# A change to a kernel

A Trainium2 kernel in Tile for eight cores. Each change is traced through the code before it is run; then its result is given, and at the end why.

## The inputs

From the reference program:

~~~python
kernel_name = 'mk_sandwich_d1_jaxref_r4_d56d23'
~~~

The reference program's inputs, by name, type and shape, before any split over the cores:

~~~text
L0_attn_x: bfloat16 [4, 1024, 512]
L0_attn_Wq: bfloat16 [512, 512]
L0_attn_Wk: bfloat16 [512, 128]
L0_attn_Wv: bfloat16 [512, 128]
L0_attn_Wo: bfloat16 [512, 512]
L0_ffn_gate_w: bfloat16 [64, 512]
L0_ffn_gate_up_proj: bfloat16 [64, 512, 384]
L0_ffn_down_proj: bfloat16 [64, 192, 512]
L0_ffn_shared_gate_w: bfloat16 [384, 512]
L0_ffn_shared_up_w: bfloat16 [384, 512]
L0_ffn_shared_down_w: bfloat16 [512, 384]
~~~

## The kernel

This version passes the check below. Parts that the changes do not touch are left out, as marked.

~~~python
import numpy as np
import concourse.bass as bass
import concourse.tile as tile
from concourse import mybir
from concourse.kernels.custom_comms.mesh import tile_mesh_allgather_device, tile_mesh_alltoall_device
G = [list(range(8))]
W8 = ("core_a", "core_b", "hbm")
BF = mybir.dt.bfloat16
F32 = mybir.dt.float32
I32 = mybir.dt.int32
U32 = mybir.dt.uint32
ALU = mybir.AluOpType
ACTF = mybir.ActivationFunctionType
AX = mybir.AxisListType
NB, S, D, E, CAP, I_, SI = 4, 1024, 512, 64, 128, 192, 384
# ... lines 16 to 27 left out
def _tables():
    import ml_dtypes
    bf = ml_dtypes.bfloat16
    inv = 1.0 / 10000.0 ** (np.arange(8, dtype=np.float32) / 8)
# ... lines 32 to 38 left out
    ident = np.eye(128, dtype=np.float32)
    tri = (np.arange(128)[:, None] <= np.arange(128)[None, :]).astype(np.float32)
# ... lines 41 to 44 left out
    selb = np.zeros((128, 8, 128), np.float32)
# ... lines 46 to 49 left out
    diag = np.zeros((128, 8, 8), np.float32)
# ... lines 51 to 55 left out
    iota1 = np.tile(np.arange(128, dtype=np.float32)[None] + 1, (128, 1))
    neg = (tri - 1.0) * 65536.0
    big = np.concatenate([ident, tri, rep, hsel, neg, selb.reshape(128, -1), diag.reshape(128, -1), iota16, lt8, iota1],
                         1).astype(bf)
    small = np.zeros((128, 40), np.float32)
    small[:, 0] = np.arange(128)
    small[:, 1] = T + 128 + np.arange(128)
    small[:, 8:40] = (np.arange(32) + 1)[None]
    return rope.astype(bf), big, small
def kernel(tc: tile.TileContext, ins: dict, outs: list) -> None:
    nc = tc.nc
    x, wq, wk, wv = (ins["L0_attn_" + k] for k in ("x", "Wq", "Wk", "Wv"))
# ... lines 68 to 74 stand in the diff
    small_d = nc.inline_tensor(small_np, name="small_tab")
    with (
        tc.sbuf_pool(name="const", bufs=1) as cp,
        tc.sbuf_pool(name="work", bufs=2) as wp,
        tc.sbuf_pool(name="ptile", bufs=5) as pp,
        tc.psum_pool(name="psS", bufs=2) as psS,
        tc.psum_pool(name="psA", bufs=1) as psA,
        tc.psum_pool(name="psM", bufs=3) as psM,
        tc.tile_pool(name="dram", bufs=1, space=bass.MemoryType.DRAM) as dp,
    ):
# ... lines 85 to 94 left out
        ident, tri, rep = big[:, 0:128], big[:, 128:256], big[0:32, 256:384]
        hsel = big[:, 384:388]
        neg = big[:, 388:516]
        selb = big[:, 516:516 + 1024].rearrange("p (b s) -> p b s", b=8)
        diag = big[:, 1540:1540 + 64]
        iota16 = big[:, 1604:1620]
        lt8 = big[:, 1620:1684].rearrange("p (e f) -> p e f", e=8)
        iota1 = big[:, 1684:1812]
# ... lines 103 to 110 left out
        mhalf = cp.tile([128, 4], F32, name="mhalf")
# ... lines 112 to 119 left out
        nc.gpsimd.tensor_copy(wb[:, :, 0:16], wks[:])
        nc.gpsimd.tensor_copy(wb[:, :, 16:32:2], wks[:, :, 1:16:2])
        nc.gpsimd.tensor_copy(wb[:, :, 17:32:2], wks[:, :, 0:16:2])
        xtab = dp.tile([T + 128, D], BF, name="xtab")
# ... lines 124 to 150 stand in the diff
                nc.tensor.transpose(ps[:, k, :], src[:, 128 * k:128 * k + 128], ident)
            o = wp.tile([128, 4, 128], BF, name=name, bufs=bufs)
            nc.vector.tensor_copy(o[:], ps[:])
            return o
        state = [dict() for _ in range(NB)]
        mv0 = cp.tile([128, NB, 2], F32, name="mv0")
# ... lines 157 to 177 left out
        small = cp.tile([128, 40], F32, name="small")
        wos = cp.tile([128, 4, D], BF, name="wos")
        gws = cp.tile([64, D], BF, name="gws")
        sgs = [pp.tile([128, D], BF, name=f"sg{c}", tag="xg", bufs=10) for c in range(3)]
        sus = [pp.tile([128, D], BF, name=f"su{c}", tag="xg", bufs=10) for c in range(3)]
        sds = [pp.tile([128, SI], BF, name=f"sd{c}", tag="xg", bufs=10) for c in range(4)]
# ... lines 184 to 218 left out
        sgT = cp.tile([128, 4, SI], BF, name="sgT")
        suT = cp.tile([128, 4, SI], BF, name="suT")
# ... lines 221 to 227 left out
        def wT_up(src, dst, k):
            ps = misc([128, 3, 128], BF)
            for c in range(3):
                nc.tensor.transpose(ps[:, c, :], src[c][:, 128 * k:128 * k + 128], ident)
            nc.vector.tensor_copy(dst[:, k, :], ps[:].rearrange("p c t -> p (c t)"))
        def wT_down(k):
            ps = misc([128, 4, 128], BF)
            for c in range(4):
                nc.tensor.transpose(ps[:, c, :], sds[c][:, 128 * k:128 * k + 128], ident)
            nc.vector.tensor_copy(sdT[:, k, :], ps[:].rearrange("p c t -> p (c t)"))
        def qkv_units(b):
            st = state[b]
            st["qp"] = wp.tile([128, S], BF, name="qp")
            st["kb"] = wp.tile([48, S], BF, name="kb")
            st["kp"] = wp.tile([128, S], BF, name="kp")
# ... lines 243 to 254 left out
                    nc.vector.tensor_tensor(st["kb"][:, sl], pb[:], ropk[:, sl], ALU.mult)
# ... lines 256 to 265 left out
                    nc.vector.tensor_tensor(st["qp"][:, sl], ps[:], rope[:, sl], ALU.mult)
            def krep(n):
                sl = slice(512 * n, 512 * n + 512)
                pk = misc([128, 512], F32)
                nc.tensor.matmul(pk[:], rep, st["kb"][0:32, sl], start=True, stop=True)
                nc.vector.tensor_scalar(st["kp"][:, sl], pk[:], 1.0, 0.0, ALU.mult, ALU.max,
                                        accum_out=st["km"][:, n:n + 1])
            def vrow(n):
                pv = misc([128, 4, 16], F32)
                for j in range(4):
                    jj = 4 * n + j
                    nc.tensor.matmul(pv[:, j, :], st["kb"][32:48, 128 * jj:128 * jj + 128], ident[32:48, 32:48],
                                     start=True, stop=True)
                nc.vector.tensor_copy(vps[b][:, 4 * n:4 * n + 4, 0:16], pv[:])
            def bound():
                qp, kp, km = st["qp"], st["kp"], st["km"]
                ex = wp.tile([128, 5], F32, name="exb")
# ... lines 283 to 291 left out
            def flag():
# ... lines 293 to 296 left out
                fl = wp.tile([1, 1], I32, name="fl")
                nc.vector.tensor_scalar(fl[:], fx[:], 4.0 * MAX_SCORE, None, ALU.is_gt)
                st["fl"] = fl
            units = []
            for n in range(2):
                for hf in range(2):
# ... lines 303 to 310 stand in the diff
                js = [0, 1, 2, 3] if J == 0 else [4, 0, 5, 1, 6, 2, 7, 3]
                for n, j in enumerate(js):
                    steps.append((b, J, j, n == 0, n == len(js) - 1))
        accs = {}
        def s_exp(b, J, j, first, last):
            st = state[b]
            qp, kp = st["qp"], st["kp"]
            qo = 128 * max(0, j - 4 * J)
            pts = []
            for hp in range(2):
                sp = psS.tile([128, 2, 512], F32, name="sp", tag="sp")
                for hh in range(2):
                    h = 2 * hp + hh
                    hs = slice(32 * h, 32 * h + 32)
                    nc.tensor.matmul(sp[:, hh, qo:512], kp[hs, 128 * j:128 * j + 128],
                                     qp[hs, 512 * J + qo:512 * J + 512], start=True, stop=(j < 4 * J),
                                     skip_group_check=True)
                if j >= 4 * J:
                    for hh in range(2):
                        nc.tensor.matmul(sp[:, hh, qo:qo + 128], ident, neg, start=False, stop=True,
                                         skip_group_check=True)
                pt = pp.tile([128, 2, 512], BF, name="pt", bufs=5)
                nc.scalar.activation(pt[:, :, qo:512], sp[:, :, qo:512], ACTF.Exp, scale=0.25)
                pts.append(pt)
            return pts, qo
        def pv_step(b, J, j, first, last, pts, qo):
            if first:
                accs[(b, J)] = psA.tile([128, 512], F32, name="acc", tag="acc")
            acc = accs[(b, J)]
            for h in range(4):
                nc.tensor.matmul(acc[32 * h:32 * h + 32, qo:512], vps[b][:, j, :], pts[h // 2][:, h % 2, qo:512],
                                 start=first, stop=last, skip_group_check=True)
            if last:
# ... lines 344 to 346 left out
        def exact_attention(b):
            st = state[b]
            qp, kp, on = st["qp"], st["kp"], st["on"]
            fl = nc.values_load(st["fl"][0:1, 0:1], min_val=0, max_val=1)
            with tc.If(fl > 0):
                sc = wp.tile([128, 2, 1024], F32, name="sc", tag="b8", bufs=4)
# ... lines 353 to 358 left out
                with tc.For_i(0, 8) as i:
                    nc.vector.tensor_scalar(bias, kcol, qi[:], -1.0e30, ALU.is_gt, ALU.mult)
                    for h in range(4):
                        qh = pb[:, 3, 128 * h:128 * h + 128]
                        nc.vector.tensor_scalar(qh, qp[:, bass.ds(i * 128, 128)], hsel[:, h:h + 1], None, ALU.mult)
                        sp = psS.tile([128, 2, 512], F32, name="sx", tag="sp")
# ... lines 365 to 382 left out
        def norm_out(b, J):
            st = state[b]
            if "on" not in st:
                st["on"] = wp.tile([128, 8, 4, 16], BF, name="on")
            on, asb = st["on"], st["asb"]
            ps = misc([128, 4, 4, 32], F32)
            for i in range(4):
                nc.tensor.matmul(ps[:, i].rearrange("p h d -> p (h d)"), asb[:, 128 * i:128 * i + 128], ident,
                                 start=True, stop=True)
            rc = wp.tile([128, 4, 4, 1], F32, name="rc")
            nc.vector.reciprocal(rc[:], ps[:, :, :, 16:17])
            nc.vector.tensor_tensor(on[:, 4 * J:4 * J + 4], ps[:, :, :, 0:16],
                                    rc[:].to_broadcast([128, 4, 4, 16]), ALU.mult)
            if J == 1:
                exact_attention(b)
                of = wp.tile([128, 8, 64], BF, name="of")
                tile_mesh_alltoall_device(tc, of[:], on[:].rearrange("p i h d -> p i (h d)"), replica_groups=G)
                st["of"] = of
        mws = cp.tile([128, NB, 8, 16], BF, name="mws")
        def post_units(b):
            st = state[b]
            def u1():
                st["oT"] = transpose4(st["of"][:].rearrange("p r f -> p (r f)"), "oT")
            def u2():
# ... lines 407 to 419 stand in the diff
            def u4():
                xn2 = wp.tile([128, D], BF, name="xn2")
                nc.vector.tensor_scalar(xn2[:], st["z"][:], st["mv2"][:, 0:1], st["r2"][:], ALU.subtract, ALU.mult)
                st["xn2"] = xn2
                if b == NB - 1:
                    st["xa"] = wp.tile([128, 8, D], BF, name="xa", tag="b8", bufs=4)
                    dst = st["xa"][:]
# ... lines 427 to 433 stand in the diff
                pg = misc([128, E], F32)
                for k in range(4):
                    nc.tensor.matmul(pg[:], st["x2T"][:, k, :], gwT[:, k, :], start=(k == 0), stop=(k == 3))
                lg = wp.tile([128, E + 2], F32, name="lg")
# ... lines 438 to 446 left out
                mw = wp.tile([128, 8, 16], BF, name="mw")
                lrv = lr[:, 0:E].rearrange("p (r e) -> p r e", r=8)
                nc.vector.tensor_scalar(mw[:, :, 0:8], lrv, 1.0e38, None, ALU.is_ge)
                ex = wp.tile([128, E], F32, name="ex")
                es = wp.tile([128, 1], F32, name="es")
                nc.scalar.activation(ex[:], lg[:, 0:E], ACTF.Exp, bias=nm[:], accum_out=es[:])
                st["mw"], st["ex"], st["es"] = mw, ex, es
            def u6():
                mw = st["mw"]
                rs = wp.tile([128, 1], F32, name="rs")
# ... lines 457 to 464 stand in the diff
                st["pgt"] = misc([128, 3, 128], F32)
                for c in range(3):
                    for k in range(4):
                        nc.tensor.matmul(st["pgt"][:, c, :], sgT[:, k, 128 * c:128 * c + 128], st["x2T"][:, k, :],
# ... lines 469 to 472 left out
            def s2():
                put = misc([128, 3, 128], F32)
                for c in range(3):
                    for k in range(4):
                        nc.tensor.matmul(put[:, c, :], suT[:, k, 128 * c:128 * c + 128], st["x2T"][:, k, :],
                                         start=(k == 0), stop=(k == 3))
                tg = wp.tile([128, 3, 128], F32, name="tg", bufs=1)
                nc.vector.scalar_tensor_tensor(tg[:], st["th"][:], 1.0, st["pgt"][:], ALU.add, ALU.mult)
# ... lines 481 to 487 stand in the diff
            M = mws[:, b]
            big_eng = nc.vector if tail else nc.gpsimd
            def r1():
                C = misc([128, 8, 8], F32)
                nc.tensor.matmul(C[:], tri, M[:, :, 0:8], start=True, stop=False, skip_group_check=True)
# ... lines 493 to 499 left out
                pos = wp.tile([128, 8, 8], I32, name="pos")
# ... lines 501 to 516 left out
            def r2a():
# ... lines 518 to 522 left out
            def r2():
                HI, hl = st["HI"], st["hl"]
                LO = wp.tile([128, 64, 8], BF, name="LO")
                nc.vector.tensor_tensor(LO[:], hl[:, 1].unsqueeze(2).to_broadcast([128, 64, 8]),
                                      iota16[:, 0:8].unsqueeze(1).to_broadcast([128, 64, 8]), ALU.is_equal)
                LV = wp.tile([128, 8, 3, 8, 8], BF, name="LV", bufs=3)
                LOt = LO[:].rearrange("p (t e) b -> p t (e b)", t=8)
                big_eng.tensor_tensor(LV[:, :, 0].rearrange("p t e b -> p t (e b)"), LOt,
                                      small[:, 8 + 8 * b:16 + 8 * b].unsqueeze(2).to_broadcast([128, 8, 64]), ALU.mult)
                nc.vector.tensor_scalar(LV[:, :, 1].rearrange("p t e b -> p t (e b)"), LOt, small[:, 0:1], None, ALU.mult)
# ... lines 533 to 566 stand in the diff
                xg = pp.tile([128, D], BF, name="xg", tag="xg", bufs=10)
# ... lines 568 to 574 stand in the diff
                    gu[e] = psS.tile([96, 4, 128], F32, name="gu", tag="sp")
                for c in (2 * half, 2 * half + 1):
                    for k in range(4):
                        nc.tensor.matmul(gu[e][:, c, :], gus[:, wid(e), k, 96 * c:96 * c + 96], xT(e, k),
                                         start=(k == 0), stop=(k == 3))
                if half == 0:
                    th = wp.tile([96, 2, 128], F32, name="eth")
                    nc.scalar.activation(th[:], gu[e][:, 0:2, :], ACTF.Tanh, scale=0.5)
                    hd[e] = th
            def hidden(e):
                tg = wp.tile([96, 2, 128], F32, name="etg")
                nc.vector.scalar_tensor_tensor(tg[:], hd[e][:], 1.0, gu[e][:, 0:2, :], ALU.add, ALU.mult)
                h = wp.tile([96, 2, 128], BF, name="ehd")
                nc.vector.tensor_tensor(h[:], tg[:], gu[e][:, 2:4, :], ALU.mult)
                hd[e] = h
            def down(e):
                po = psA.tile([128, 512], F32, name="po", tag="acc")
                for c in range(2):
                    nc.tensor.matmul(po[:], hd[e][:, c, :], dns[:, wid(e), c, :], start=(c == 0), stop=(c == 1))
# ... lines 594 to 610 stand in the diff
            ms = msum[0]
            c1 = misc([128, 8], F32)
            nc.tensor.matmul(c1[:], ones[:], ms[:], start=True, stop=True)
            act = wp.tile([128, 8], F32, name="act", bufs=1)
            nc.vector.tensor_scalar(act[:], c1[:], CAP - 0.5, None, ALU.is_lt)
# ... lines 616 to 620 left out
            ia = wp.tile([128, 8], F32, name="iam", bufs=1)
            nc.vector.tensor_scalar(ia[:], iota16[:, 0:8], 100.0, None, ALU.subtract)
            P = cp.tile([128, 8, 8], BF, name="P")
            nc.vector.tensor_tensor(P[:], rk[:].unsqueeze(1).to_broadcast([128, 8, 8]),
                                    ia[:].unsqueeze(2).to_broadcast([128, 8, 8]), ALU.is_equal)
            ids = cp.tile([128, 9], I32, name="ids")
            with nc.allow_low_precision("one-hot sums of small integers"):
                nc.vector.tensor_tensor(t64[:], P[:], iota16[:, 0:8].unsqueeze(1).to_broadcast([128, 8, 8]), ALU.mult)
                nc.vector.tensor_reduce(ids[:, 0:8], t64[:], AX.X, ALU.add)
                nc.vector.tensor_reduce(ids[:, 8:9], act[:], AX.X, ALU.add)
                nc.vector.tensor_tensor(t64[:], P[:], ms[:].unsqueeze(1).to_broadcast([128, 8, 8]), ALU.mult)
# ... lines 632 to 641 stand in the diff
            tm = wp.tile([128, 16, 4, 8], BF, name="tm", bufs=1)
            nc.vector.tensor_tensor(tm[:], M.rearrange("p t (v e) -> p (t v) e", v=2).unsqueeze(2).to_broadcast([128, 16, 4, 8]),
                                    ae["P"][:, gs, :].unsqueeze(1).to_broadcast([128, 16, 4, 8]), ALU.mult)
            mr = wp.tile([128, 8, 2, 4], BF, name="mr2", bufs=1)
            with nc.allow_low_precision("one-hot selection is exact"):
                nc.vector.tensor_reduce(mr[:].rearrange("p t v a -> p (t v) a"), tm[:], AX.X, ALU.add)
            C = misc([128, 8, 4], F32)
            nc.tensor.matmul(C[:], ones[:], ae["msr"][:, gs].unsqueeze(1).to_broadcast([128, 8, 4]),
                             start=True, stop=False, skip_group_check=True)
            nc.tensor.matmul(C[:], tri, mr[:, :, 0, :], start=False, stop=False, skip_group_check=True)
            for t in range(7):
                nc.tensor.matmul(C[:, t + 1:8, :], ones[:], mr[:, t:t + 1, 0, :].to_broadcast([128, 7 - t, 4]),
                                 start=False, stop=(t == 6), skip_group_check=True)
# ... lines 655 to 729 stand in the diff
            pr = st["pr"]
            ps = misc([128, 512], F32)
            for k in range(3):
# ... lines 733 to 848 stand in the diff
            final(3)
            final(2)
~~~

## The check

Each version is built for the chip and then run in the instruction-level simulator with its race detector on. The run must end, and the outputs must be finite and agree with the reference within bounds. A version can fail by a data race, a semaphore race, a deadlock, NaN or inf, wrong values, a read of memory that it has not written, or a refusal by the build. The simulator fills memory that was never written with NaN and refuses most reads of bytes that still belong to an earlier tile. Tile gives a tile its slot at its first write; tiles of one tag take their slots in the order in which the code first writes them, while other ready work may be reordered; a deadlock over slots is found when the kernel is built. The race detector takes semaphore waits and drains, with what follows from them, as order. Queue order serves between TensorE's matmuls and transposes, except in the row-tile case below; on another engine it does not order a compute instruction's write after an earlier compute instruction's read, whatever the distance. It also counts as data races, when nothing orders them, two engines on one PSUM bank and 32-partition quadrant, reads included; two matmuls from different row tiles of one tiling mode into one bank and quadrant; and two Pool instructions in which different Q7 cores both read or both write the same 16 partitions, the cores being counted from each operand's start partition. A wait on an engine's compute instruction covers its earlier compute instructions. Most reads of SBUF or PSUM bytes last written under another tensor's name are refused, padding included.

## Change 1, to the kernel above

~~~diff
--- before.py
+++ after.py
@@ -68,7 +68,6 @@
     wo = ins["L0_attn_Wo"]
     gw, gup, dwn = ins["L0_ffn_gate_w"], ins["L0_ffn_gate_up_proj"], ins["L0_ffn_down_proj"]
     sg, su, sd = ins["L0_ffn_shared_gate_w"], ins["L0_ffn_shared_up_w"], ins["L0_ffn_shared_down_w"]
-    out = outs[0][:, :, :].rearrange("b (r p) d -> b p r d", p=128)
     rope_np, big_np, small_np = _tables()
     rope_d = nc.inline_tensor(rope_np, name="rope_tab")
     big_d = nc.inline_tensor(big_np, name="big_tab")
@@ -124,27 +123,18 @@
         ptab = dp.tile([T + 128, D], BF, name="ptab")
         def misc(shape, dt):
             return psM.tile(shape, dt, name="m", tag="m")
-        def rstd(var, name, pool):
+        def rstd(var, name):
             r = wp.tile([128, 1], F32, name=name)
             ve = wp.tile([128, 1], F32, name=name + "e")
             nc.vector.tensor_scalar(ve[:], var, EPS, None, ALU.add)
-            if pool:
-                nc.gpsimd.tensor_tensor(r[:], ve[:], mhalf[:, 0:1], ALU.pow)
-                return r
-            q = wp.tile([128, 1], F32, name=name + "q")
-            nc.vector.tensor_scalar(q[:].bitcast(I32), ve[:].bitcast(I32), 1, None, ALU.arith_shift_right)
-            nc.vector.tensor_scalar(r[:].bitcast(I32), q[:].bitcast(I32), -1, 0x5F3759DF, ALU.mult, ALU.add)
-            for c in (3.0, 12.0, 768.0):
-                nc.vector.tensor_scalar(q[:], r[:], r[:], ve[:], ALU.mult, ALU.mult)
-                nc.vector.scalar_tensor_tensor(r[:], q[:], c, r[:], ALU.subtract, ALU.mult)
-            nc.vector.tensor_scalar(r[:], r[:], -1.0 / 8192, None, ALU.mult)
+            nc.gpsimd.tensor_tensor(r[:], ve[:], mhalf[:, 0:1], ALU.pow)
             return r
-        def lnstats(src, name, pool=False):
+        def lnstats(src, name):
             st = wp.tile([128, 6], F32, name=name + "s")
             nc.vector.bn_stats(st[:], src)
             mv = wp.tile([128, 2], F32, name=name + "mv")
             nc.vector.bn_aggr(mv[:], st[:])
-            return mv, rstd(mv[:, 1:2], name + "r", pool)
+            return mv, rstd(mv[:, 1:2], name + "r")
         def transpose4(src, name, bufs=2):
             ps = misc([128, 4, 128], BF)
             for k in range(4):
@@ -303,8 +293,8 @@
                     units.append((0, .43, .6 * hf, lambda n=n, hf=hf: kv(n, hf)))
                 for hf in range(2):
                     units.append((0, .43, .6 * hf, lambda n=n, hf=hf: q(n, hf)))
-                units += [(.5, .22, .6, lambda n=n: krep(n)), (0, .22, .13, lambda n=n: vrow(n))]
-            return units + [(0, 0, .8, bound), (1, .1, .2, flag)]
+                units += [(0, .22, .6, lambda n=n: krep(n)), (0, .22, .13, lambda n=n: vrow(n))]
+            return units + [(0, 0, 2.4, bound), (0, .1, .3, flag)]
         steps = []
         for b in range(NB):
             for J in range(2):
@@ -407,13 +397,13 @@
                 ps = misc([128, 512], F32)
                 for k in range(4):
                     nc.tensor.matmul(ps[:], st["oT"][:, k, :], wos[:, k, :], start=(k == 0), stop=(k == 3))
-                st["mv"], st["r"] = lnstats(ps[:], "lna", b == NB - 1)
+                st["mv"], st["r"] = lnstats(ps[:], "lna")
                 st["y"] = ps
             def u3():
                 z = cp.tile([128, D], F32, name=f"z{b}")
                 nc.vector.scalar_tensor_tensor(z[:], st["y"][:], st["r"][:], xs[:, b, :], ALU.mult, ALU.add)
                 st["z"] = z
-                st["mv2"], st["r2"] = lnstats(z[:], "lnb", b == NB - 1)
+                st["mv2"], st["r2"] = lnstats(z[:], "lnb")
                 mr = cp.tile([128, 1], F32, name=f"mr{b}")
                 nc.vector.tensor_tensor(mr[:], st["mv"][:, 0:1], st["r"][:], ALU.mult)
                 st["mr"] = mr
@@ -427,7 +417,7 @@
                 else:
                     dst = xtab[S * b:S * b + S, :].rearrange("(r p) f -> p r f", p=128)
                 tile_mesh_allgather_device(tc, dst, xn2[:], "R p f -> S p R f", replica_groups=G,
-                                           stream="last" if b == NB - 1 else None)
+                                           stream="x")
             def u4b():
                 st["x2T"] = transpose4(st["xn2"], "xT", bufs=4)
             def u5():
@@ -457,8 +447,9 @@
                 nc.vector.reciprocal(rs[:], st["es"][:])
                 nc.vector.scalar_tensor_tensor(mw[:, :, 8:16], st["ex"][:].rearrange("p (r e) -> p r e", r=8), rs[:],
                                                mw[:, :, 0:8], ALU.mult, ALU.mult)
-                tile_mesh_alltoall_device(tc, mws[:, b], mw[:], replica_groups=G)
-            return [(0, .22, .33, u1), (1.2, .85, .75, u2), (1.5, 0, 1.35, u3), (1.5, 0, .46, u4), (1.2, .22, .33, u4b), (1.2, .15, .75, u5), (1.5, 0, .3, u6)]
+                tile_mesh_alltoall_device(tc, mws[:, b], mw[:], replica_groups=G, stream="w")
+            return [(0, .22, .35, u1), (0, .85, .85, u2), (1.2, 0, 1.7, u3), (1.2, 0, .5, u4), (0, .22, .35, u4b),
+                    (0, .25, 1.1, u5), (.5, 0, .4, u6)]
         def shared_units(b):
             st = state[b]
             def s1():
@@ -481,7 +472,7 @@
                 hs = cp.tile([128, 3, 128], BF, name=f"hs{b}")
                 nc.vector.scalar_tensor_tensor(hs[:], tg[:], 0.5, put[:], ALU.mult, ALU.mult)
                 st["hs"] = hs
-            return [(1, .65, 0, s1), (1.2, .65, .94, s2)]
+            return [(0, .65, .4, s1), (0, .65, 1.0, s2)]
         msum = [None]
         def route_units(b, tail):
             st = state[b]
@@ -533,34 +524,37 @@
                 big_eng.tensor_tensor(LV[:, :, 2], LO[:].rearrange("p (t e) b -> p t e b", t=8),
                                       M[:, :, 8:16].unsqueeze(3).to_broadcast([128, 8, 8, 8]), ALU.mult)
                 st["HI"], st["LV"] = HI, LV
-            return [(4.5, .3, .8, r1), (1, 0, 1.1, r2a), (.5, 0, .8, r2)]
-        def slots(b0, nb):
-            Gp = misc([128, 3, 64], F32)
-            n = 0
-            for b in range(b0, b0 + nb):
+            return [(5.5, .5, 1.2, r1), (0, 0, 1.2, r2a), (0, 0, 1.0, r2)]
+        def slot_units(b0, nb, res):
+            tl = {}
+            def acc(b):
+                if b == b0:
+                    tl["G"] = misc([128, 3, 64], F32)
                 HIt = state[b]["HI"][:].rearrange("p (t e) a -> p t (e a)", t=8)
                 LV = state[b]["LV"]
                 for t in range(8):
-                    nc.tensor.matmul(Gp[:], HIt[:, t, :], LV[:, t].rearrange("p v e b -> p v (e b)"),
-                                     start=(n == 0), stop=(n == 8 * nb - 1))
-                    n += 1
-            gm = wp.tile([128, 3, 64], BF, name="gm")
-            nc.vector.tensor_tensor(gm[:], Gp[:], diag.unsqueeze(1).to_broadcast([128, 3, 64]), ALU.mult)
-            R = misc([128, 3, 8], F32)
-            gmv = gm[:].rearrange("p v (e b) -> p b v e", b=8)
-            for bb in range(8):
-                nc.tensor.matmul(R[:], selb[:, bb, :], gmv[:, bb], start=(bb == 0), stop=(bb == 7))
-            rs = wp.tile([128, 3, 8], F32, name="rsb")
-            nc.vector.tensor_copy(rs[:], R[:])
-            inv = wp.tile([128, 8], F32, name="inv")
-            nc.vector.tensor_scalar(inv[:], rs[:, 0], 0.5, small[:, 1:2], ALU.is_lt, ALU.mult)
-            ia = wp.tile([128, 8], F32, name="ia")
-            nc.vector.scalar_tensor_tensor(ia[:], rs[:, 0], 128.0, rs[:, 1], ALU.mult, ALU.add)
-            idx = wp.tile([128, 8], U32, name="idx")
-            nc.vector.scalar_tensor_tensor(idx[:], ia[:], -128.0, inv[:], ALU.add, ALU.add)
-            wsl = wp.tile([128, 8], F32, name="wsl")
-            nc.vector.tensor_scalar(wsl[:], rs[:, 2], 0.5, None, ALU.mult)
-            return idx, wsl, rs
+                    nc.tensor.matmul(tl["G"][:], HIt[:, t, :], LV[:, t].rearrange("p v e b -> p v (e b)"),
+                                     start=(b == b0 and t == 0), stop=(b == b0 + nb - 1 and t == 7))
+                if b == b0 + nb - 1:
+                    tl["gm"] = wp.tile([128, 3, 64], BF, name="gm")
+                    nc.vector.tensor_tensor(tl["gm"][:], tl["G"][:], diag.unsqueeze(1).to_broadcast([128, 3, 64]), ALU.mult)
+            def fold():
+                R = misc([128, 3, 8], F32)
+                gmv = tl["gm"][:].rearrange("p v (e b) -> p b v e", b=8)
+                for bb in range(8):
+                    nc.tensor.matmul(R[:], selb[:, bb, :], gmv[:, bb], start=(bb == 0), stop=(bb == 7))
+                rs = wp.tile([128, 3, 8], F32, name="rsb")
+                nc.vector.tensor_copy(rs[:], R[:])
+                inv = wp.tile([128, 8], F32, name="inv")
+                nc.vector.tensor_scalar(inv[:], rs[:, 0], 0.5, small[:, 1:2], ALU.is_lt, ALU.mult)
+                ia = wp.tile([128, 8], F32, name="ia")
+                nc.vector.scalar_tensor_tensor(ia[:], rs[:, 0], 128.0, rs[:, 1], ALU.mult, ALU.add)
+                idx = wp.tile([128, 8], U32, name="idx")
+                nc.vector.scalar_tensor_tensor(idx[:], ia[:], -128.0, inv[:], ALU.add, ALU.add)
+                wsl = wp.tile([128, 8], F32, name="wsl")
+                nc.vector.tensor_scalar(wsl[:], rs[:, 2], 0.5, None, ALU.mult)
+                res["idx"], res["wsl"] = idx, wsl
+            return [(0, .65, .25 if b == b0 + nb - 1 else 0, lambda b=b: acc(b)) for b in range(b0, b0 + nb)] + [(0, .6, 1.1, fold)]
         def gathers(idx):
             xgs = []
             for e in range(8):
@@ -568,7 +562,7 @@
                 nc.gpsimd.indirect_dma_start(xg[:], None, xtab[:, :], bass.IndirectOffsetOnAxis(ap=idx[:, e:e + 1], axis=0))
                 xgs.append(xg)
             return xgs
-        def expert_pieces(n, trans, xT, wsl, outs, wid):
+        def expert_pieces(n, trans, xT, wsl, outs, wid, after=None):
             gu, hd = {}, {}
             def up(e, half):
                 if half == 0:
@@ -594,17 +588,17 @@
                 if e % 2 == 0:
                     outs.append(pp.tile([128, 2, 512], BF, name="eo", tag="pt", bufs=5))
                 nc.scalar.activation(outs[-1][:, e % 2, :], po[:], ACTF.Copy, scale=wsl[:, e:e + 1])
-            pieces = [lambda: trans(0)] if trans else []
+            pieces = [(0, .22, .35, lambda: trans(0))] if trans else []
             for e in range(n):
                 if trans and e < n - 1:
-                    pieces.append(lambda e=e: trans(e + 1))
-                pieces.append(lambda e=e: up(e, 0))
-                pieces.append(lambda e=e: up(e, 1))
+                    pieces.append((0, .22, .35, lambda e=e: trans(e + 1)))
+                pieces.append((0, .5, 0, lambda e=e: up(e, 0)))
+                pieces.append((0, .5, 0, lambda e=e: up(e, 1)))
                 if e:
-                    pieces.append(lambda e=e: (down(e - 1), hidden(e)))
+                    pieces.append((.2, .43, .75, lambda e=e: (down(e - 1), hidden(e), after(e - 1) if after else None)))
                 else:
-                    pieces.append(lambda e=e: hidden(e))
-            pieces.append(lambda: down(n - 1))
+                    pieces.append((.2, 0, .75, lambda e=e: hidden(e)))
+            pieces.append((.1, .43, 0, lambda: (down(n - 1), after(n - 1) if after else None)))
             return pieces
         ae = {}
         def active_experts():
@@ -632,10 +626,6 @@
                 msr = cp.tile([128, 8], BF, name="msr")
                 nc.vector.tensor_reduce(msr[:], t64[:], AX.X, ALU.add)
             ae["P"], ae["ids"], ae["msr"] = P, ids, msr
-        def first_slots():
-            ae["sl1"] = slots(0, 3)
-        def first_gathers():
-            ae["xg1"] = gathers(ae["sl1"][0])
         def positions(g):
             M = mws[:, NB - 1]
             gs = slice(4 * g, 4 * g + 4)
@@ -655,75 +645,77 @@
             pos = wp.tile([128, 8, 4], F32, name="pos2", bufs=1)
             nc.vector.tensor_tensor(pos[:], C[:], mr[:, :, 0, :], ALU.mult)
             return mr, pos
-        def last_round(g, part, fill):
+        def last_units(g, part):
             st = state[NB - 1]
-            ids = ae["ids"]
-            reg = [nc.values_load(ids[0:1, 4 * g + a:4 * g + a + 1], engines={mybir.EngineType.PE}, min_val=0, max_val=7)
-                   for a in range(4)]
-            mr, pos = positions(g)
-            xa = st["xa"]
-            gp = [psS.tile([128, 2, 512], F32, name="gp", tag="sp") for _ in range(2)]
-            oh = []
-            for t in range(8):
+            v = {"oh": [], "xk": [], "dt": {}, "eo": []}
+            def load():
+                ids = ae["ids"]
+                v["reg"] = [nc.values_load(ids[0:1, 4 * g + a:4 * g + a + 1], engines={mybir.EngineType.PE},
+                                           min_val=0, max_val=7) for a in range(4)]
+            def posn():
+                v["mr"], v["pos"] = positions(g)
+                v["gp"] = [psS.tile([128, 2, 512], F32, name="gp", tag="sp") for _ in range(2)]
+            def hot(t):
                 if t % 2 == 0:
-                    o2 = wp.tile([128, 2, 4, 128], BF, name=f"oh{t}", tag=("qp", "kp")[t // 4])
-                o = o2[:, t % 2]
+                    v["o2"] = wp.tile([128, 2, 4, 128], BF, name=f"oh{t}", tag=("qp", "kp")[t // 4])
+                o = v["o2"][:, t % 2]
                 for a in range(4):
-                    nc.vector.tensor_scalar(o[:, a, :], iota1, pos[:, t, a:a + 1], None, ALU.is_equal)
-                oh.append(o)
+                    nc.vector.tensor_scalar(o[:, a, :], iota1, v["pos"][:, t, a:a + 1], None, ALU.is_equal)
+                v["oh"].append(o)
                 for k in range(4):
-                    nc.tensor.matmul(gp[k // 2][:, k % 2, :], xa[:, t, 128 * k:128 * k + 128],
+                    nc.tensor.matmul(v["gp"][k // 2][:, k % 2, :], st["xa"][:, t, 128 * k:128 * k + 128],
                                      o.rearrange("p a s -> p (a s)"), start=(t == 0), stop=(t == 7))
-            xk = []
-            for k in range(4):
-                xt = pp.tile([128, 512], BF, name=f"xk{k}", tag="xg", bufs=10)
-                if k % 2:
-                    nc.scalar.copy(xt[:], gp[k // 2][:, k % 2, :])
-                else:
-                    nc.vector.tensor_copy(xt[:], gp[k // 2][:, k % 2, :])
-                xk.append(xt)
-            ws = misc([128, 4], F32)
-            for a in range(4):
-                for t in range(8):
-                    nc.tensor.matmul(ws[:, a:a + 1], oh[t][:, a, :], mr[:, t, 1, a:a + 1], start=(t == 0), stop=(t == 7))
-            wsl = wp.tile([128, 4], F32, name="wsl2", bufs=1)
-            nc.vector.tensor_scalar(wsl[:], ws[:], 0.5, None, ALU.mult)
-            dt = {}
+            def evac():
+                for k in range(4):
+                    xt = pp.tile([128, 512], BF, name=f"xk{k}", tag="xg", bufs=10)
+                    src = v["gp"][k // 2][:, k % 2, :]
+                    if k % 2:
+                        nc.scalar.copy(xt[:], src)
+                    else:
+                        nc.vector.tensor_copy(xt[:], src)
+                    v["xk"].append(xt)
+            def weights():
+                ws = misc([128, 4], F32)
+                for a in range(4):
+                    for t in range(8):
+                        nc.tensor.matmul(ws[:, a:a + 1], v["oh"][t][:, a, :], v["mr"][:, t, 1, a:a + 1],
+                                         start=(t == 0), stop=(t == 7))
+                nc.vector.tensor_scalar(wsl[:], ws[:], 0.5, None, ALU.mult)
             def disp(a):
                 ps = misc([128, 8, 128], BF)
                 for t in range(8):
-                    nc.tensor.transpose(ps[:, t, :], oh[t][:, a, :], ident)
-                dt[a] = wp.tile([128, 8, 128], BF, name=f"dt{a}", tag=("kb", "LV")[a // 2], bufs=(2, 3)[a // 2])
-                nc.vector.tensor_copy(dt[a][:], ps[:])
-            if fill:
-                for e in range(2, 8):
-                    fill(4)
-                    scatter(sl1[0], eo1, e)
-                fill(1)
-            eo = []
-            pieces = expert_pieces(4, None, lambda a, k: xk[k][:, 128 * a:128 * a + 128], wsl, eo,
-                                   lambda a: bass.ds(reg[a], 1))
-            for n, pc in enumerate(pieces):
-                pc()
-                if n % 3 == 0 and len(dt) < 4:
-                    disp(len(dt))
-            for t2 in range(4):
+                    nc.tensor.transpose(ps[:, t, :], v["oh"][t][:, a, :], ident)
+                dt = wp.tile([128, 8, 128], BF, name=f"dt{a}", tag=("kb", "LV")[a // 2], bufs=(2, 3)[a // 2])
+                nc.vector.tensor_copy(dt[:], ps[:])
+                v["dt"][a] = dt
+            def combine(t2):
                 sp = psS.tile([128, 2, 512], F32, name="cmb", tag="sp")
                 for h in range(2):
                     for a in range(4):
-                        nc.tensor.matmul(sp[:, h, :], dt[a][:, 2 * t2 + h, :], eo[a // 2][:, a % 2, :],
+                        nc.tensor.matmul(sp[:, h, :], v["dt"][a][:, 2 * t2 + h, :], v["eo"][a // 2][:, a % 2, :],
                                          start=(a == 0), stop=(a == 3))
                 if g == 0:
                     nc.vector.tensor_copy(part[:, 2 * t2, :], sp[:, 0, :])
                     nc.scalar.copy(part[:, 2 * t2 + 1, :], sp[:, 1, :])
                 else:
                     nc.vector.tensor_tensor(part[:, 2 * t2:2 * t2 + 2, :], part[:, 2 * t2:2 * t2 + 2, :], sp[:], ALU.add)
+            wsl = wp.tile([128, 4], F32, name="wsl2", bufs=1)
+            ex = expert_pieces(4, None, lambda a, k: v["xk"][k][:, 128 * a:128 * a + 128], wsl, v["eo"],
+                               lambda a: bass.ds(v["reg"][a], 1))
+            mix = []
+            for n, pc in enumerate(ex):
+                mix.append(pc)
+                if n % 3 == 0 and n < 12:
+                    mix.append((0, .5, .65, lambda a=n // 3: disp(a)))
+            head = [(5.5, .4, 2.0, posn)] + [(0, .9, .65, lambda t=t: hot(t)) for t in range(8)]
+            head += [(0, 0, 1.3, evac), (0, .4, .2, weights)]
+            return load, head, mix + [(.3, 1.8, .7, lambda t2=t2: combine(t2)) for t2 in range(4)]
         def scatter(idx, outs, e):
             nc.gpsimd.indirect_dma_start(ptab[:, :], bass.IndirectOffsetOnAxis(ap=idx[:, e:e + 1], axis=0),
                                          outs[e // 2][:, e % 2, :], None, compute_op=ALU.add)
         def collect(b, src):
             pr = wp.tile([128, 8, D], BF, name="pr", tag="b8", bufs=4)
-            tile_mesh_alltoall_device(tc, pr[:], src, replica_groups=G, stream=(None, "f1", "f2", "last")[b])
+            tile_mesh_alltoall_device(tc, pr[:], src, replica_groups=G, stream="x" if b == 3 else "f")
             state[b]["pr"] = pr
         def final(b):
             st = state[b]
@@ -733,116 +725,177 @@
                 nc.tensor.matmul(ps[:], st["hs"][:, k, :], sdT[:, k, :], start=(k == 0), stop=False)
             for q in range(8):
                 nc.tensor.matmul(ps[:], ident, pr[:, q, :], start=False, stop=(q == 7))
-            mv, rr = lnstats(ps[:], "lnf", b == NB - 1)
+            mv, rr = lnstats(ps[:], "lnf")
             y = wp.tile([128, D], F32, name="y")
             nc.vector.scalar_tensor_tensor(y[:], ps[:], rr[:], st["z"][:], ALU.mult, ALU.add)
             cc = wp.tile([128, 1], F32, name="cc")
             nc.vector.scalar_tensor_tensor(cc[:], mv[:, 0:1], rr[:], st["mr"][:], ALU.mult, ALU.add)
             yo = wp.tile([128, D], BF, name="yo")
             nc.vector.tensor_scalar(yo[:], y[:], cc[:], None, ALU.subtract)
-            ya = wp.tile([128, 8, D], BF, name="ya", tag="b8", bufs=4)
-            tile_mesh_allgather_device(tc, ya[:], yo[:], "R p f -> S p R f", replica_groups=G,
-                                       stream=(None, "f1", "f2", "last")[b])
-            nc.sync.dma_start(out=out[b], in_=ya[:])
+            ya = dp.tile([S, D], BF, name=f"ya{b}")
+            tile_mesh_allgather_device(tc, ya[:, :].rearrange("(r p) f -> p r f", p=128), yo[:], "R p f -> S p R f",
+                                       replica_groups=G, stream="x" if b == 3 else "f")
+            nc.sync.dma_start(out=outs[0][b], in_=ya[:, :])
+        FP = 1.3
         class Chain:
-            def __init__(self, units, start=0.0):
+            def __init__(self, units, start):
                 self.u, self.ready = list(units), start + units[0][0]
-        def run_chains(chains, now, pe, dve, force=()):
-            for ch in list(chains):
-                while ch.u and (ch in force or (ch.ready <= now and pe >= .7 * ch.u[0][1] and dve >= .7 * ch.u[0][2])):
-                    _, p, d, fn = ch.u.pop(0)
-                    fn()
-                    pe -= p
-                    dve -= d
-                    if ch.u:
-                        ch.ready = now + ch.u[0][0]
-                        if ch.u[0][0] > 0 and ch not in force:
-                            break
-            return pe, dve
-        wunits = [(0, .15, .3, wT_gate)]
-        wtail = [lambda s_=s_, d_=d_, k=k: wT_up(s_, d_, k) for s_, d_ in ((sgs, sgT), (sus, suT)) for k in range(4)]
-        wtail += [lambda k=k: wT_down(k) for k in range(3)]
-        dur = [1.8, 1.4, .95, .55, 1.8, 1.8, 1.4, 1.8, .95, 1.8, .55, 1.8]
+        est = {"pe": 0.0, "dve": 0.0}
+        def emit(ch):
+            _, p, d, fn = ch.u.pop(0)
+            fn()
+            done = ch.ready
+            if p:
+                done = est["pe"] = max(est["pe"], done) + p * FP
+                done += .15
+            if d:
+                done = est["dve"] = max(est["dve"], done) + d
+                done += .2
+            if ch.u:
+                ch.ready = done + ch.u[0][0]
+            return done
+        def fill(chains, limit, dlimit):
+            again = True
+            while again:
+                again = False
+                for ch in chains:
+                    if not ch.u:
+                        continue
+                    _, p, d, _ = ch.u[0]
+                    now = est["pe"] if p else max(est["pe"], est["dve"])
+                    if ch.ready <= now and (not p or est["pe"] + p * FP <= limit) and est["dve"] + d <= dlimit:
+                        emit(ch)
+                        again = True
+                        break
+        wtail = [(0, .2, .3, lambda s_=s_, d_=d_, k=k: wT_up(s_, d_, k)) for s_, d_ in ((sgs, sgT), (sus, suT)) for k in range(4)]
+        wtail += [(0, .25, .35, lambda k=k: wT_down(k)) for k in range(3)]
         eng = {mybir.EngineType.PE, mybir.EngineType.Activation, mybir.EngineType.DVE, mybir.EngineType.Pool}
         with tc.manual_schedule(engines=eng):
             u0 = qkv_units(0)
             for u in u0[:-2]:
                 u[3]()
-            now, pe, dve = 0.0, 0.0, 0.0
-            u1q = qkv_units(1)
-            qch = Chain(u0[-2:] + [(2, *u1q[0][1:])] + u1q[1:], 2.0)
-            wch = Chain(wunits, 18.0)
-            low = [wch]
-            prev = norm = None
+            e0 = e1 = 0.0
+            qch = Chain(u0[-2:] + qkv_units(1), 1.0)
+            low = [Chain([(0, .15, .3, wT_gate)], 30.0)]
+            norms = []
+            prev = None
+            def add_norm(b, J, ready):
+                def go():
+                    norm_out(b, J)
+                norms.append((Chain([(0, 1.2 if J else .3, .7, go)], ready), b, J))
+            def run_norms(limit):
+                nonlocal qch, low
+                while norms and (norms[0][0].ready <= limit):
+                    ch, b, J = norms.pop(0)
+                    done = emit(ch)
+                    if J == 1 and b + 1 < NB:
+                        if b + 2 < NB:
+                            qch = Chain(qkv_units(b + 2), done)
+                        low = low + [Chain(post_units(b) + route_units(b, False), done + 5.5)]
             for i, stp in enumerate(steps):
                 b, J, j, first, last = stp
-                k = i % 12
-                if k == 0 and b:
-                    run_chains([qch], now, 0, 0, force=[qch])
-                    if b + 1 < NB:
-                        qch = Chain(qkv_units(b + 1), now + 4.0)
-                    pch = post_units(b - 1) + route_units(b - 1, False)
-                    low = low + [Chain(pch, now + 4.0)]
+                if first and J == 0:
+                    while qch.u:
+                        emit(qch)
                 cur = (stp, s_exp(*stp))
+                n = (512 - cur[1][1]) / 512
+                sc = (.22 * n + (.12 if j >= 4 * J else 0)) * FP
+                x = .05 + .853 * n
+                est["pe"] = max(est["pe"], e0) + sc
+                e0 = max(e1, est["pe"] + .25) + x
+                est["pe"] = max(est["pe"], e1) + sc
+                p1, e1 = e1, max(e0, est["pe"] + .25) + x
                 if prev is not None:
                     pv_step(*prev[0], *prev[1])
-                pe = min(pe, .4) + max(0, 1.1 * dur[k] - .75)
-                dve = min(dve, .5) + 1.1 * dur[k]
-                pe, dve = run_chains([qch] + low, now, pe, dve)
+                    est["pe"] = max(est["pe"], p1 + .2) + .3 * FP
+                    if prev[0][4]:
+                        est["dve"] = max(est["dve"], est["pe"] + .2) + .6
+                        add_norm(*prev[0][:2], est["dve"] + .2)
+                run_norms(est["pe"])
+                lim = e1 - .6
+                fill([qch] + low if b < 3 else low + [qch], lim, max(lim, est["pe"]) + 1.0)
                 low = [c for c in low if c.u]
-                if norm:
-                    norm_out(*norm)
-                    pe, dve = pe - .25, dve - 1.0
-                norm = prev[0][:2] if prev is not None and prev[0][4] else None
-                now += 1.3 * dur[k]
                 prev = cur
             pv_step(*prev[0], *prev[1])
-            norm_out(3, 1)
-            for c in low:
-                run_chains([c], now, 0, 0, force=[c])
-            eo1, xT1 = [], {}
-            u1, u2, u3, u4, u4b, u5, u6 = (u[3] for u in post_units(3))
-            sl1 = slots(0, 3)
-            for w in wtail:
-                w()
-            u1()
-            u2()
-            u3()
-            u4()
-            xg1 = gathers(sl1[0])
-            active_experts()
+            est["pe"] = max(est["pe"], e1) + .4
+            est["dve"] = max(est["dve"], est["pe"]) + .6
+            add_norm(3, 1, est["dve"] + .2)
+            run_norms(1e9)
+            t0 = est["pe"]
+            res, eo1, xT1, xg1, sent = {}, [], {}, [], []
+            wsl1 = cp.tile([128, 8], F32, name="wsl1")
+            def first_gathers():
+                nc.vector.tensor_copy(wsl1[:], res["wsl"][:])
+                xg1.extend(gathers(res["idx"]))
             def trans1(e):
                 xT1[e] = transpose4(xg1[e], "xgT")
-            bg = expert_pieces(8, trans1, lambda e, k: xT1[e][:, k, :], sl1[1], eo1, lambda e: e)
-            def halves(b):
-                s1, s2 = (u[3] for u in shared_units(b))
-                return [s1, s2]
-            for b in range(3):
-                bg += halves(b)
-            wn = 0
-            def fillbg(n):
-                for _ in range(n):
-                    if bg:
-                        bg.pop(0)()
-            u4b()
-            u5()
-            u6()
+            def shared(b):
+                return [u for u in shared_units(b)]
+            pool = [0.0]
+            def after1(e):
+                sent.append(est["pe"] + 1.0)
+            scattered = [0]
+            def scatters(now):
+                while scattered[0] < len(sent) and max(pool[0], sent[scattered[0]]) <= now:
+                    scatter(res["idx"], eo1, scattered[0])
+                    scattered[0] += 1
+                    pool[0] = now + 4.6
+            left = [u for c in low for u in c.u]
+            lead = low[0].ready - (left[0][0] if left else 0) if left else t0
+            bchain = Chain(left + slot_units(0, 3, res) + wtail + [(0, 0, .1, first_gathers)]
+                           + [(4.0, *u[1:]) if n == 0 else u for n, u in enumerate(
+                               [(0, .1, 1.9, active_experts)] + expert_pieces(
+                                   8, trans1, lambda e, k: xT1[e][:, k, :], wsl1, eo1, lambda e: e, after1))],
+                           max(lead, t0))
+            hchain = Chain([u for b in range(3) for u in shared(b)], t0 + 15)
+            part = wp.tile([128, 8, D], BF, name="part", tag="b8", bufs=4)
+            nact = None
+            A = Chain(post_units(3), t0 + 5.5)
+            def run_main(A, others):
+                while A.u:
+                    _, p, d, _ = A.u[0]
+                    tgt = max(A.ready, est["pe"] if p else 0)
+                    fill(others, max(tgt, est["pe"]) + .3, max(tgt, est["dve"]) + .6)
+                    if A.u[0][1] and est["pe"] < A.ready:
+                        nxt = min([c.ready for c in others if c.u] + [A.ready])
+                        if est["pe"] < nxt < A.ready:
+                            est["pe"] = nxt
+                            scatters(est["pe"])
+                            continue
+                    scatters(max(est["pe"], A.ready))
+                    emit(A)
+            run_main(A, [bchain])
+            load, head, rest = last_units(0, part)
+            while not ae.get("P"):
+                emit(bchain)
             nact = nc.values_load(ae["ids"][0:1, 8:9], min_val=0, max_val=8)
-            fillbg(5)
-            for e in range(2):
-                fillbg(4)
-                scatter(sl1[0], eo1, e)
-            part = wp.tile([128, 8, D], BF, name="part", tag="b8", bufs=4)
-            last_round(0, part, fillbg)
-            fillbg(len(bg))
+            load()
+            A = Chain(head, est["dve"])
+            while est["pe"] < A.ready and bchain.u:
+                emit(bchain)
+                scatters(est["pe"])
+            while len(bchain.u) in range(2, 32) and len(bchain.u) % 4 in (1, 2):
+                emit(bchain)
+            run_main(A, [hchain])
+            run_main(Chain(rest, est["pe"]), [bchain, hchain])
+            while bchain.u:
+                emit(bchain)
+                scatters(est["pe"])
+            scatters(1e9)
+            for _ in range(8):
+                scatters(1e9)
+            while hchain.u:
+                emit(hchain)
             for b in range(2):
                 collect(b, ptab[S * b:S * b + S, :].rearrange("(r p) f -> p r f", p=128))
             with tc.If(nact > 4):
-                last_round(1, part, None)
+                load, head, rest = last_units(1, part)
+                load()
+                for u in head + rest:
+                    u[3]()
             collect(3, part[:])
-            h1, h2 = halves(3)
-            h1()
-            h2()
+            for u in shared(3):
+                u[3]()
             final(0)
             collect(2, ptab[S * 2:S * 3, :].rearrange("(r p) f -> p r f", p=128))
             final(1)
~~~

### Trace

1. Hunks in diff order.
   - The `out` view goes; `outs[0][b]` is used instead.
   - `rstd` loses its VectorE branch; every call uses the Pool `pow` into `r`.
   - Unit costs change in `qkv_units`, `post_units`, `shared_units` and `route_units`.
   - Streams become "x", "w" and "f".
   - `slots` becomes `slot_units`: PSUM tile `tl["G"]` of tag "m" now lives over three units.
   - `expert_pieces` yields tuples and an `after` hook.
   - `last_round` becomes `last_units`, using tags "sp", "qp"/"kp", "xg", "kb"/"LV" and "wsl2".
   - `final` gathers into DRAM tile `ya{b}`.
   - The driver is replaced by `Chain`, `emit`, `fill`, `run_main` and `scatters`.

2. `rstd`: `nc.gpsimd.tensor_tensor(r[:], ve[:], mhalf[:, 0:1], ALU.pow)` has only SBUF operands, so the PSUM ban on GpSimd is not touched. `ve` is written by VectorE just before under the same name. `mhalf` already served this call. Closed.

3. `final`: `ya` is a DRAM tile of [1024, 512]; the allgather fills it through the (r p) view and the sync DMA copies it whole. With row = 128 r + p, the flat copy gives the same output as the old `out` view. The DMA's read follows a tracked write. Closed.

4. Does `tl["G"]` starve tag "m" with 3 slots? In the tail, G is held over `acc(0)` to `acc(2)`, and `st["y"]` is held from `u2` to `u3` in the other chain. That makes two, with one left for transient tiles. `pgt` belongs to `hchain`, which starts only after G is consumed, because `active_experts` follows the slot units in `bchain`. The three-slot limit holds there.

5. Tag "xg" has 10 slots: 8 gathered tiles, then 4 `xk`. Two slots are free after the `sds` transposes, so `xk2` and `xk3` need `trans1(0)` and `trans1(1)` issued before `evac`. While the head runs, `bchain` is not offered. After `active_experts`, with `est["dve"]` = V, the head is ready at V + 5.5. Pieces go out with `est["pe"]`: t0 at V+.49, t1 at 1.48, up0 at 2.83 and 3.63, hidden0 (VectorE), t2 at 5.22, up1 at 6.57. That stops the loop with 33 - 7 = 26 left. This assumes `est["pe"]` starts no later than V. Three transposes are out, so this closes.

6. Tag "sp": `gp` takes both slots, so no `gu` may be open. 26 % 4 = 2 emits up1's second half; 25 % 4 = 1 emits (down0, hidden1); 24 % 4 = 0 stops. `gu[1]` is consumed, so both slots can free. In the `rest` phase each chain has at most one open `gu`, two in total; "eth" and "ehd" likewise hold one per chain against the pool's 2.

7. Tag "pt": `eo1` takes 4 tiles and `eo` 2, against 5 slots. A sixth write waits for scatters on `eo1[0]`, which sit on Pool and do not wait on that write. No cycle is visible.

8. Are all eight scatters issued? The old code called `scatter(sl1[0], eo1, e)` for e in 0..1 and 2..7 unconditionally. The new one is:
   `while scattered[0] < len(sent) and max(pool[0], sent[scattered[0]]) <= now:` with body `scatter(...)`, `scattered[0] += 1`, `pool[0] = now + 4.6`.
   The final flush is `scatters(1e9)` and then `for _ in range(8): scatters(1e9)`. First trip: pool is small, one scatter is issued, pool becomes 1e9 + 4.6. Second loop test: 1e9 + 4.6 <= 1e9 is false. All eight further calls pass the same `now`, so each tests the same false condition. The flush therefore issues exactly one scatter at most.

9. How many are pending at the flush? `after1` sets `sent = est["pe"] + 1.0`. The last piece (down7) appends scatter 7, but scatter 6 is appended only one piece earlier and moves `pool[0]` 4.6 past its own call, so 7 is pending at the loop's last call. Scatter 6 must then have gone earlier. In the draining loop, call X6 the time after (down5, hidden6); sent5 is X6+.09. The next calls are at X6+1.75, 2.55, 3.46 (down6, hidden7) and 5.22 (down7). Scatter 5 goes at X6+1.75 at best, so pool is X6+6.35, past 5.22. Scatter 6 misses and two are pending: 6 goes in the flush, 7 never.

10. Does `bchain` reach that loop with (down5, hidden6) still unissued? After step 6 it holds 24 pieces: 5 transposes and 19 larger ones. In `run_main(Chain(rest, ...), [bchain, hchain])`, `fill` allows PE work only to `max(tgt, est["pe"]) + .3`. Between an up of A and the `disp` behind it the room is .15 + .3 = .45, less than .65 for an up or .56 for a down. Larger room comes after four `disp` (about 1.3), four hidden pieces (about 1.4 to 1.6) and three combines (about 1.65), and a down also fits before each hidden piece (.65) and before the first combine (.75). A second up needs .65 + .15 + .65 = 1.45, so most of these rooms take one piece and a combine at most two, fewer with transposes in the way. Likely at least five larger pieces stay: hidden6's piece, up7 twice, hidden7's piece and down7. That is the case of step 9. The margin is thin, as the estimates rest on float clocks.

11. Effect: `ptab` lacks the weighted output of local expert 7 on each core for batches 0 to 2. `collect` reads rows that are initialised and otherwise summed, so values stay finite. `final` normalises the sum, so tokens routed to those eight experts of 64 shift by order one. `eo1[3]` merely loses one reader, and nothing waits for the missing scatter.

12. Streams: each core issues the same order on "x", "w" and "f", since the emission is decided at build time from constants. The Trainium skill does not say how these collectives use a stream.

13. Weighing: the slot tags close on the counts above. The flush of step 8 is definitely limited to one scatter; the pending count of two is likely by steps 9 and 10. The forecast is finite outputs that miss one expert's contribution.

Verdict before the run: it gives wrong values (chance of passing: 27 in 100).

### Result

The version deadlocked.

~~~text
concourse.bass_interp.DeadlockException: Deadlock detected!
Tile oT_1924 (needed by I-1925, InstTensorCopy from kernel.py::143) is waiting for a slot of tag 'oT' (without tag= or offset=, a tile's tag is its name) of pool 'work' (bufs=2); all of that tag's slots are held by oT_1019, oT_1475.
If the tiles on a line above must be live at the same time, raise bufs= for their tag or give some of them another tag.
Core 0, ins I-1995, InstTensorCopy from kernel.py::335 deadlocked waiting for instruction I-1925, InstTensorCopy from kernel.py::143 to start in instruction I-1995
Core 0, ins I-1997, InstMatmult from kernel.py::380 deadlocked waiting for instruction I-1995, InstTensorCopy from kernel.py::335 to complete in instruction I-1997
Core 0, ins I-1998, InstMatmult from kernel.py::380 deadlocked waiting for instruction I-1995, InstTensorCopy from kernel.py::335 to complete in instruction I-1998
Core 0, ins I-1998, InstMatmult from kernel.py::380 deadlocked waiting for instruction I-1997, InstMatmult from kernel.py::380 to start in instruction I-1998
Core 0, ins I-1999, InstMatmult from kernel.py::380 deadlocked waiting for instruction I-1998, InstMatmult from kernel.py::380 to start in instruction I-1999
Core 0, ins I-2000, InstMatmult from kernel.py::380 deadlocked waiting for instruction I-1997, Ins
~~~

## Trying a fix

The message, cut at its end, says that `oT_1924` needs a slot of tag `oT`, whose two slots `oT_1019` and `oT_1475` hold; I-1925 and I-1995 wait behind it. `u1` writes an `oT` and `u2` reads it. `u2` costs .85 * 1.3 = 1.105 of PE time, while `lim = e1 - .6` leaves at most 2 * .903 - .286 - .74 = .78 in a step. So each post chain parks at `u2`, and `low = low + [...]` lets the next chain's `u1` go: three tiles. A repair must finish one post chain before another joins `low`. Draining at the append also bounds `of` and tag "m"; more `oT` slots would not. Separately, steps 8 and 9 found the flush that sends one scatter; its clock must be reset too.

~~~diff
--- before.py
+++ after.py
@@ -790,4 +790,7 @@
                     done = emit(ch)
                     if J == 1 and b + 1 < NB:
+                        for c in low:
+                            while c.u:
+                                emit(c)
                         if b + 2 < NB:
                             qch = Chain(qkv_units(b + 2), done)
@@ -884,4 +887,5 @@
             scatters(1e9)
             for _ in range(8):
+                pool[0] = 0.0
                 scatters(1e9)
             while hchain.u:
~~~

At most one unfinished post chain is now in `low`, so batch 2's `oT` finds batch 0's slot free; in the tail batches 2 and 3 take the two slots. `wT_gate` stands first in `low` and precedes every drained `u5`. Eight flush trips with the clock reset send all pending scatters. The drain moves the estimated clocks, on which the tail's counts for "xg" and "sp" rest, and faults in the new tail or its streams may still be hidden. Chance of passing: 62 in 100.

The patched version passed the check.

The pass confirms that the two edits together remove the deadlock; the patched version was not run on a chip. The scatter hunk was not tested alone. The patch cures the fault but orders more than needed: "A repair must finish one post chain" is too strong, as passing `u2` frees the `oT`. It gives up spreading batches 0 and 1 from `u2` to `r2` over the attention. Splitting `u2` is another place to mend.

## Why change 1 failed

The deciding rule comes from the message and the stated check: a slot frees only after its tile's readers, so in a fixed issue order no write may wait for a reader that stands behind it. `fill` broke it by skipping a head that did not fit and trying the next chain.

The old driver's test `pe >= .7 * ch.u[0][1]` asked only .595 for `u2`, against a credit that could reach about 1.6. That let the reader go out in the loop.

On a chip. The build stops while the instructions are being ordered, so no program exists and nothing reaches a chip.

The trace in hindsight. No step visited `st["oT"] = transpose4(..., "oT")`, whose default is `bufs=2`, nor ran `fill` inside the attention loop. Step 13 said "The slot tags close on the counts above", yet the counts covered "m", "xg", "sp", "eth", "ehd" and "pt", mostly in the tail. Step 10 did compare room with unit cost, but only in `run_main`. The same comparison with `lim = e1 - .6` was the one to make.

Steps 8 to 11 found that the final flush issues at most one scatter. That reading of the loop is right. Whether two were pending was not shown: the build stopped first, and the patched version resets the clock on each trip, so its pass does not tell.

To carry over. When a greedy driver fills several chains in a fixed issue order, compare each unit's cost with the largest room it can get. If a reader's unit can stall while later chains still run the allocating unit, count those tiles against `bufs`.
